# A change to a kernel

A Trainium2 kernel in raw Bass. Each change is traced through the code before it is run; then its result is given, and at the end why.

## The inputs

From the reference program:

~~~python
kernel_name = 'mk_prb_d2_jaxref_r4_91a37f'
~~~

The reference program's inputs, by name, type and shape:

~~~text
L0_attn_x: float32 [1, 4096, 256]
L0_attn_Wq: float32 [1024, 256]
L0_attn_Wk: float32 [1024, 256]
L0_attn_Wv: float32 [1024, 256]
L0_attn_Wo: float32 [256, 1024]
L0_attn_Wg: float32 [16, 256]
L0_attn_Wb: float32 [16, 256]
L0_attn_cq_w: float32 [1024, 1, 4]
L0_attn_cq_b: float32 [1024]
L0_attn_ck_w: float32 [1024, 1, 4]
L0_attn_ck_b: float32 [1024]
L0_attn_cv_w: float32 [1024, 1, 4]
L0_attn_cv_b: float32 [1024]
L0_ffn_router_w: float32 [16, 256]
L0_ffn_router_bias: float32 [16]
L0_ffn_up_proj: float32 [16, 256, 128]
L0_ffn_gate_proj: float32 [16, 256, 128]
L0_ffn_down_proj: float32 [16, 128, 256]
L0_ffn_sh_gate: float32 [256, 256]
L0_ffn_sh_up: float32 [256, 256]
L0_ffn_sh_down: float32 [256, 256]
L1_attn_Wq: float32 [256, 256]
L1_attn_bq: float32 [256]
L1_attn_Wk: float32 [256, 256]
L1_attn_bk: float32 [256]
L1_attn_Wv: float32 [256, 256]
L1_attn_bv: float32 [256]
L1_attn_Wo: float32 [256, 256]
L1_attn_bo: float32 [256]
L1_ffn_router_prob: float32 [4, 512, 4]
L1_ffn_norm_w: float32 [256]
L1_ffn_norm_b: float32 [256]
L1_ffn_q_w: float32 [256, 256]
L1_ffn_q_b: float32 [256]
L1_ffn_k_w: float32 [256, 256]
L1_ffn_k_b: float32 [256]
L1_ffn_v_w: float32 [256, 256]
L1_ffn_v_b: float32 [256]
L1_ffn_o_w: float32 [256, 256]
L1_ffn_o_b: float32 [256]
~~~

## The kernel

This version passes the check below. Parts that the changes do not touch are left out, as marked.

~~~python
from contextlib import ExitStack
import numpy as np
import concourse.bass as bass
from concourse import mybir
F32 = mybir.dt.float32
F16 = mybir.dt.float16
U32 = mybir.dt.uint32
ALU = mybir.AluOpType
ACT = mybir.ActivationFunctionType
AX = mybir.AxisListType
P = 128
T = 4096
D = 256
KC = D // P
NT = T // P
BLK = 512
NB = T // BLK
H0, KD = 16, 64
NPAIR = H0 * KD // P
C = 64
NCH = T // C
CPB = BLK // C
LEVELS = 6
TAPS = 4
NE, HID = 16, 128
# ... lines 26 to 37 left out
def shape_constants():
    p = np.arange(P)
    half, s = p // C, p % C
    t = np.arange(C)
# ... lines 42 to 74 left out
    at = 0
    for name, a in parts.items():
        CONST_COLS[name] = (at, at + a.shape[1])
        at += a.shape[1]
# ... lines 79 to 85 left out
def looped(nc, eng, count):
    return nc.Fori(0, count, engines=[eng.engine], hint_back_edge=True)
# ... lines 88 to 90 left out
    for (sem, _), value in zip(waits, values):
        eng.wait_ge(sem, value)
def phase_norm_router(nc, g, ctx):
    def sb(name, shape, dt=F32):
        return ctx.enter_context(nc.sbuf_tensor(name, shape, dt))
    def ps(name, shape):
        return ctx.enter_context(nc.psum_tensor(name, shape, F32))
    sems = []
    def sem(name):
        sems.append(ctx.enter_context(nc.semaphore(name)))
        return sems[-1]
    G = BLK // P
    x_all = sb("x_all", [P, NT, D])
    stats = sb("stats", [P, G, 6])
    mean_var = sb("mean_var", [P, G, 2])
    var_eps = sb("var_eps", [P, G])
# ... lines 107 to 115 stand in the diff
    top_f = sb("top_f", [P, G, 2])
    gap = sb("gap", [P, G])
    gap_e = sb("gap_e", [P, G])
    total = sb("total", [P, G])
    share = sb("share", [P, G])
    chosen = [sb(f"chosen{k}", [P, NT, NE]) for k in range(TOPK)]
    both = sb("both", [P, NT, NE])
    tile_sum = sb("tile_sum", [NT, NE])
    sum_before = sb("sum_before", [NT, NT, NE])
    n_tok = sb("n_tok", [NE, 1])
    above = sb("above", [NE, NT])
    n_tile = sb("n_tile", [NE, 1])
    n_tile_b = sb("n_tile_b", [NE, P])
# ... lines 129 to 132 left out
    late = sb("late_const", [P, CONSTANTS.shape[1] - EARLY_COLS])
    def late_c(name):
        return late[:, CONST_COLS[name][0] - EARLY_COLS:CONST_COLS[name][1] - EARLY_COLS]
    z_gates = sb("z_gates", [P, NCH, 2 * NPAIR])
    log_decay = sb("log_decay", [P, NCH, NPAIR])
    CPT = P // NPAIR
    sums_t = sb("sums_t", [P, NCH // CPT, P])
    z_abs = sb("z_abs", [P, NCH, NPAIR])
    z_exp = sb("z_exp", [P, NCH, NPAIR])
    z_ln = sb("z_ln", [P, NCH, NPAIR])
    b_exp = sb("b_exp", [P, NCH, NPAIR])
    p_xt = [ps(f"p_xt{n}", [P, 512]) for n in range(G)]
    p_logits = ps("p_logits", [P, 512])
# ... lines 146 to 152 stand in the diff
    logit_d, top_d, at_d, gap_d, gap_e_d = (sem(s) for s in ("logit_d", "top_d", "at_d", "gap_d", "gap_e_d"))
    wt_d, chosen_d, both_d = (sem(s) for s in ("wt_d", "chosen_d", "both_d"))
    tile_sum_d, tile_sum_s, sum_before_d, n_tok_d, n_tok_s, above_d, n_tile_d, n_tile_b_d = (
        sem(s) for s in ("tile_sum_d", "tile_sum_s", "sum_before_d", "n_tok_d", "n_tok_s", "above_d", "n_tile_d", "n_tile_b_d"))
    last_tile_d, last_tile_s, done_by_d, owner_d, owner_s, slot_mm, picked_d, slot_d, slot_s = (
        sem(s) for s in ("last_tile_d", "last_tile_s", "done_by_d", "owner_d", "owner_s", "slot_mm", "picked_d", "slot_d", "slot_s"))
    tail_v, tail_a = sem("tail_v"), sem("tail_a")
    cum_d, rows_d, sums_out = sem("cum_d"), sem("rows_d"), sem("sums_out")
    g.used_sems = sems
# ... lines 162 to 173 stand in the diff
        for dst, src in g.proj_loads:
            sp.dma_start(dst, src).then_inc(g.proj_in, 16)
        for dst, src in g.expert_loads:
            sp.dma_start(dst, src).then_inc(g.experts_in, 16)
        sp.wait_ge(tail_v, 6)
        for q in range(NCH // CPT):
            for h in range(2):
                sp.dma_start(g.sums_d[q * CPT:(q + 1) * CPT, h, :].rearrange("c (n t) -> c n t", t=C),
                             sums_t[:, q, h * C:(h + 1) * C]).then_inc(sums_out, 16)
        sp.wait_ge(rows_out, 16 * NB)
        sp.wait_ge(sums_out, 16 * 2 * (NCH // CPT))
# ... lines 185 to 192 stand in the diff
                v.bn_stats(stats[:, r, :], x_all[:, bass.ds(i * G + r, 1), :].rearrange("p a d -> p (a d)")).then_inc(stats_d, 1)
            for r in range(G):
                wait_apart(dve, g, (stats_d, i * G + (r + 1)))
                v.bn_aggr(mean_var[:, r, :], stats[:, r, :]).then_inc(mean_d, 1)
        def normalise(i):
            dve.wait_ge(rstd_d, i + 1)
            dve.wait_ge(xt_d, i * G)
            dve.wait_ge(rows_out, i * 16)
            for r in range(G):
                v.tensor_scalar(xn[:, r, :], x_all[:, bass.ds(i * G + r, 1), :].rearrange("p a d -> p (a d)"),
# ... lines 203 to 209 stand in the diff
            for r in range(G):
                v.max(top[:, r, :], logits[:, r, :]).then_inc(top_d, 1)
            dve.wait_ge(top_d, i * G + G)
            v.tensor_tensor(gap[:], top[:, :, 1], top[:, :, 0], ALU.subtract).then_inc(gap_d, 1)
            for r in range(G):
                v.max_index(top_at[:, r, :], top[:, r, :], logits[:, r, :]).then_inc(at_d, 1)
            dve.wait_ge(at_d, i * G + G)
            v.tensor_copy(top_f[:], top_at[:, :, 0:2]).then_inc(wt_d, 1)
            dve.wait_ge(gap_e_d, i + 1)
            v.tensor_scalar(total[:], gap_e[:], 1.0, None, ALU.add).then_inc(wt_d, 1)
            dve.wait_ge(wt_d, i * 5 + 2)
            v.reciprocal(share[:], total[:]).then_inc(wt_d, 1)
            dve.wait_ge(wt_d, i * 5 + 3)
            v.tensor_scalar(g.weight[:, bass.ds(i * G, G), 0], share[:], 0.5, None, ALU.mult).then_inc(wt_d, 1)
            dve.wait_ge(wt_d, i * 5 + 4)
            v.tensor_tensor(g.weight[:, bass.ds(i * G, G), 1], g.weight[:, bass.ds(i * G, G), 0], gap_e[:], ALU.mult).then_inc(wt_d, 1)
            for r in range(G):
                for k in range(TOPK):
                    v.tensor_scalar(chosen[k][:, bass.ds(i * G + r, 1), :].rearrange("p a e -> p (a e)"), g.c("iota"), top_f[:, r, k:k + 1], None,
# ... lines 229 to 239 stand in the diff
        v.tensor_tensor(both[:], chosen[0][:], chosen[1][:], ALU.add).then_inc(both_d, 1)
        zg, zb = z_gates[:, :, 0:NPAIR], z_gates[:, :, NPAIR:]
        dve.wait_ge(z_d, NB)
        v.scalar_tensor_tensor(z_abs[:], zg, -1.0, zg, ALU.mult, ALU.max).then_inc(tail_v, 1)
        dve.wait_ge(tail_a, 2)
        v.scalar_tensor_tensor(log_decay[:], zg, 0.0, z_ln[:], ALU.min, ALU.subtract).then_inc(tail_v, 1)
        dve.wait_ge(tail_a, 3)
        v.tensor_scalar(b_exp[:], b_exp[:], 1.0, None, ALU.add).then_inc(tail_v, 1)
        dve.wait_ge(tail_v, 3)
        v.reciprocal(g.beta[:], b_exp[:]).then_inc(tail_v, 1)
        def slots():
            dve.wait_ge(late_in, 32)
            dve.wait_ge(tile_sum_d, 1)
            v.tensor_copy(tile_sum[:], p_logits[0:NT, 0:NE]).then_inc(tile_sum_s, 1)
# ... lines 254 to 257 left out
            v.tensor_copy(n_tok[:], p_gates[0:NE, 0:1]).then_inc(n_tok_s, 1)
# ... lines 259 to 265 left out
            v.tensor_copy(last_tile[:], p_gates[0:NE, 4:5]).then_inc(last_tile_s, 1)
# ... lines 267 to 277 left out
            v.tensor_scalar(g.owner[:], p_gates[:, 8:8 + SLOT_TILES], NE - 1.0, None, ALU.min).then_inc(owner_s, 1)
# ... lines 279 to 284 left out
    def _(pool):
        po = nc.gpsimd
        po.memset(g.minus_half[:], -0.5).then_inc(eps_d, 1)
        with looped(nc, pool, NB) as i:
            wait_apart(pool, g, (xn_d, i * G), (mean_d, i * G + G))
            po.tensor_scalar(var_eps[:], mean_var[:, :, 1], EPS, None, ALU.add).then_inc(eps_d, 1)
            pool.wait_ge(eps_d, i + 2)
            po.tensor_tensor(rstd[:], var_eps[:], spread(g.minus_half[:], [P, G]), ALU.pow).then_inc(rstd_d, 1)
            wait_apart(pool, g, (stage_d, i * G + G))
            po.tensor_copy(g.xn_t[:, :, bass.ds(i * BLK, BLK)].rearrange("p c (r t) -> p c r t", r=G),
                           xn_t[:].rearrange("p r c t -> p c r t")).then_inc(kept_d, 1)
    @block.scalar
    def _(act):
        a = nc.scalar
        def stage(i):
            act.wait_ge(lin_d, i)
            act.wait_ge(kept_d, i)
            act.wait_ge(xn_d, i * G + G)
            for r in range(G):
                act.wait_ge(xt_d, i * G + (r + 1))
# ... lines 305 to 312 stand in the diff
        stage(0)
        with looped(nc, act, NB - 1) as i:
            exponential(i)
            stage(i + 1)
        exponential(NB - 1)
        act.wait_ge(tail_v, 1)
        a.activation(z_exp[:], z_abs[:], ACT.Exp, scale=-1.0).then_inc(tail_a, 1)
        act.wait_ge(tail_a, 1)
        a.activation(z_ln[:], z_exp[:], ACT.Ln, bias=1.0).then_inc(tail_a, 1)
        a.activation(b_exp[:], z_gates[:, :, NPAIR:], ACT.Exp, scale=-1.0).then_inc(tail_a, 1)
    @block.tensor
    def _(pe):
        te = nc.tensor
        pe.wait_ge(w_in, 48)
        pe.wait_ge(g.const_in, 16)
        def products(i):
            pe.wait_ge(stage_d, i * G)
            for r in range(G):
                pe.wait_ge(xn_d, i * G + (r + 1))
                for c in range(KC):
                    last = te.transpose(p_xt[r][:, c * P:(c + 1) * P], xn[:, r, c * P:(c + 1) * P], g.c("eye"))
                last.then_inc(xt_d, 1)
            pe.wait_ge(logit_d, i)
            pe.wait_ge(z_d, i)
# ... lines 337 to 360 stand in the diff
            te.matmul(p_slot[:], ones[0:NT, :], sum_before[:].rearrange("p r e -> p (r e)"), start=False, stop=False)
            pe.wait_ge(n_tile_d, 1)
            te.matmul(p_gates[0:NE, 4:5], late_c("experts_up_to")[0:NE, :], n_tile[:], start=True, stop=True).then_inc(last_tile_d, 1)
            pe.wait_ge(n_tile_b_d, 1)
            te.matmul(p_slot[:], n_tile_b[:], late_c("slots_before")[0:NE, :], start=False, stop=True).then_inc(slot_mm, 1)
            pe.wait_ge(done_by_d, 1)
            te.matmul(p_gates[:, 8:8 + SLOT_TILES], ones[0:NE, :], done_by[:], start=True, stop=True).then_inc(owner_d, 1)
        products(0)
        with looped(nc, pe, NB - 1) as i:
            products(i + 1)
        slots()
        pe.wait_ge(tail_v, 2)
        te.matmul(p_cum[:], g.c("running"), log_decay[:].rearrange("p c n -> p (c n)"), start=True, stop=True).then_inc(cum_d, 1)
# ... lines 374 to 377 left out
def phase_projections(nc, g, ctx):
    def sb(name, shape, dt=F32):
        return ctx.enter_context(nc.sbuf_tensor(name, shape, dt))
    sems = []
    def sem(name):
        sems.append(ctx.enter_context(nc.semaphore(name)))
        return sems[-1]
# ... lines 385 to 387 left out
    RING = 4
# ... lines 389 to 393 left out
    CPH = HB // (2 * C)
# ... lines 395 to 419 left out
    def _(sp):
        sp.dma_start(conv_w[:], g.given["conv_w"][:, :, :, :]).then_inc(conv_in, 16)
        sp.dma_start(conv_b[:], g.given["conv_b"][:, :, :]).then_inc(conv_in, 16)
        def store(n, p, h):
            sp.dma_start(g.couples_d["kqv"[n]][h * CPH:(h + 1) * CPH, :, p, :].rearrange("c k t -> k c t"),
                         conv_of(n, p)[:, h * HB:(h + 1) * HB].rearrange("k (c t) -> k c t", t=2 * C)).then_inc(stored[n], 16)
# ... lines 426 to 441 left out
    def _(pe):
        te = nc.tensor
# ... lines 444 to 451 left out
        for j, n, p in groups():
            for b in range(NB):
                u = j * NB + b
                if u >= RING:
                    pe.wait_ge(raw_d, u + 1 - RING)
                for c in range(KC):
                    last = te.matmul(p_proj[u % RING][:], g.proj_w_sb[:, n, c, p * P:(p + 1) * P], g.xn_t[:, c, b * BLK:(b + 1) * BLK],
# ... lines 459 to 463 left out
    def _(act):
# ... lines 465 to 483 left out
        for j, n, p in groups():
            for b in range(NB):
                u = j * NB + b
# ... lines 487 to 495 left out
                a.activation(raw[:, j % 2, HALO + b * BLK:HALO + (b + 1) * BLK], p_proj[u % RING][:], ACT.Copy).then_inc(raw_d, 1)
# ... lines 497 to 505 left out
    def _(dve):
# ... lines 507 to 512 left out
        def taps(j, n, p, h):
            dve.wait_ge(raw_d, j * NB + (h + 1) * (NB // HALVES))
# ... lines 515 to 538 left out
def phase_delta(nc, g, ctx):
    def sb(name, shape, dt=F32):
        return ctx.enter_context(nc.sbuf_tensor(name, shape, dt))
    def ps(name):
        return ctx.enter_context(nc.psum_tensor(name, [P, NPAIR, C], F32))
    sems = []
    def sem(name):
        sems.append(ctx.enter_context(nc.semaphore("d_" + name)))
        return sems[-1]
    def sem2(name):
        return [sem(f"{name}{x}") for x in range(2)]
    W = [P, NPAIR, C]
# ... lines 551 to 554 left out
    k_t, q_t, v_t = (sb(n, [P, 2, NPAIR, 2, C]) for n in ("k_t", "q_t", "v_t"))
    sums = sb("sums", [P, 2, NPAIR, C])
    wo = sb("wo", [P, NPAIR, D])
    diff = [sb(f"diff{x}", W) for x in range(2)]
    grow = sb("grow", [P, 4, NPAIR, C + 1])
    rel = sb("rel", [P, 4, NPAIR, C + 1])
    upper = [sb(f"upper{x}", W) for x in range(2)]
    k_g = sb("k_g", [P, 4, NPAIR, C])
    qk = sb("qk", [P, 4, NPAIR, C])
# ... lines 564 to 568 left out
    inv_fin = sb("inv_fin", [P, 4, NPAIR, C])
    k_row = sb("k_row", [P, 4, NPAIR, C])
# ... lines 571 to 575 left out
    o_t = sb("o_t", [P, 2, NPAIR, C])
# ... lines 577 to 595 left out
    def heads():
        for p in range(NPAIR):
            for h in range(2):
                yield p, slice(h * C, (h + 1) * C)
    def per_pair(t, c):
        return spread(t[:, bass.ds(c, 1), :].rearrange("p a n -> p (a n)").unsqueeze(2), W)
# ... lines 602 to 621 left out
    def couples(engine, one):
        for it in (-1, 0):
            one(fixed(engine, it), fixed(engine, it + 1), fixed(engine, it + 2))
        with looped(nc, engine, TRIPS) as i:
# ... lines 626 to 633 left out
    def _(sp):
        sp.dma_start(wo[:], g.given["wo_t"].rearrange("(n p) d -> p n d", p=P)).then_inc(wo_in, 16)
        def load(name, dst, n):
            src = g.couples_d[name][bass.ds(n.c, 1)].rearrange("a p n t -> p (a n) t")
            return sp.dma_start(dst[:, n.odd].rearrange("p n x t -> p n (x t)"), src)
        def load_keys(n):
            for x in range(2):
                for h in range(2):
                    sp.dma_start(sums[h * C:(h + 1) * C, x].rearrange("p n t -> p (n t)"),
                                 spread(g.sums_d[bass.ds(n.chunk[x], 1), h, :], [C, NPAIR * C])).then_inc(k_in[n.odd], 16)
            load("k", k_t, n).then_inc(k_in[n.odd], 16)
        def load_rows(n):
            if not n.first:
                sp.wait_ge(scattered[n.odd], n.emptied)
            sp.dma_start(rows[:, n.odd, :], g.xn_d[bass.ds(n.c * P, P), :]).then_inc(rows_in[n.odd], 16)
# ... lines 649 to 652 left out
        def one(post, pre, ahead):
            if ahead is None:
                return
            if post is not None:
                for x in range(2):
                    sp.wait_ge(row_d[x], post.now)
                    sp.wait_ge(kg_d[x], post.now)
                    sp.wait_ge(grow_d[x], post.now)
            if pre is not None:
                for x in range(2):
                    sp.wait_ge(diff_d[x], pre.now)
                    sp.wait_ge(grow_d[x], pre.now)
            load_keys(ahead)
            if post is not None:
                sp.wait_ge(res_d, post.ended[1])
            load("v", v_t, ahead).then_inc(v_in[ahead.odd], 16)
            if post is not None:
                sp.wait_ge(o_d, post.ended[1])
            load("q", q_t, ahead).then_inc(q_in[ahead.odd], 16)
            load_rows(ahead)
# ... lines 673 to 676 left out
    def _(pe):
        te = nc.tensor
# ... lines 679 to 738 left out
        def project(n, pairs):
# ... lines 740 to 742 left out
            for p in pairs:
                for x in range(2):
                    last = te.matmul(out[x * C:(x + 1) * C, 0:D], o_t[:, x, p, :], wo[:, p, :], start=p == 0, stop=p == NPAIR - 1)
# ... lines 746 to 794 left out
    def _(act):
# ... lines 796 to 813 left out
        def keep_residual(n, x):
            act.wait_ge(res_d, n.ended[x])
            a.activation(resid[:], p_a[:], ACT.Copy).then_inc(ress_d, 1)
        def keep_rows(n, x):
# ... lines 818 to 820 left out
            a.activation(k_row[:, n.ring[x]], p_pre[x][:], ACT.Copy).then_inc(rows_d[x], 1)
        def keep_outputs(n, x):
            act.wait_ge(proj_d, n.last)
            act.wait_ge(o_d, n.ended[x])
            a.activation(o_t[:, x], p_a[:], ACT.Copy).then_inc(ocp_d, 1)
        def one(post, pre, ahead):
            if post is not None:
                keep_residual(post, 0)
            if pre is not None:
                keep_rows(pre, 0)
                keep_rows(pre, 1)
            if post is not None:
                keep_outputs(post, 0)
            if post is not None:
                keep_residual(post, 1)
                keep_outputs(post, 1)
            if ahead is not None:
                for x in range(2):
                    grown(ahead, x)
                    related(ahead, x)
            if post is not None:
                act.wait_ge(proj_d, post.now)
                a.activation(g.attn_tok[:, bass.ds(post.c, 1), :].rearrange("p a d -> p (a d)"),
                             p_b[:].rearrange("p n t -> p (n t)")[:, 0:D], ACT.Copy).then_inc(tok_d, 1)
# ... lines 845 to 849 left out
    def _(dve):
# ... lines 851 to 855 left out
        def decays(n, x):
# ... lines 857 to 865 left out
            v.scalar_tensor_tensor(k_g[:, r], k_t[:, r // 2, :, r % 2, :], -1.0, grow[:, r, :, 0:C], ALU.mult, ALU.mult).then_inc(kg_d[x], 1)
# ... lines 867 to 901 left out
        def one(post, pre, ahead):
            if pre is not None:
                take_upper(pre, 0)
                take_upper(pre, 1)
                attention(pre, 0)
            if post is not None:
                take_updates(post, 0)
            if pre is not None:
                attention(pre, 1)
            if post is not None:
                take_state(post, 0)
            if pre is not None:
                mask_step(pre, 0, 1)
                mask_step(pre, 1, 1)
            for k in range(1, NL):
                if pre is not None:
                    for x in range(2):
                        add_low(pre, x, k)
                        add_up(pre, x, k)
                    if k == NL - 1 and ahead is not None:
                        decays(ahead, 0)
                    mask_step(pre, 0, k + 1)
                if post is not None and k in (1, 3):
                    (take_updates if k == 1 else take_state)(post, 1)
                if pre is not None:
                    mask_step(pre, 1, k + 1)
            if ahead is not None:
                decays(ahead, 1)
            if pre is not None:
                for x in range(2):
                    add_up(pre, x, NL)
# ... lines 933 to 936 left out
    def _(pool):
# ... lines 938 to 942 left out
        def decay_state(n, x):
            pool.wait_ge(state_d, n.ended[x])
            po.tensor_tensor(state_dec[:], state[:], spread(grow[:, n.ring[x], :, C:C + 1], W), ALU.mult).then_inc(sdec_d, 1)
        def scale_rel(n, x):
            pool.wait_ge(half_d[x], n.level[0])
            pool.wait_ge(rel_d[x], n.now)
            po.tensor_tensor(upper[x][:], rel[:, n.ring[x], :, 0:C], per_pair(g.beta, n.chunk[x]), ALU.mult).then_inc(relb_d[x], 1)
# ... lines 950 to 960 left out
        def decay_updates(n, x):
            pool.wait_ge(u_d, n.ended[x])
            po.tensor_tensor(u_dec[:], u[:], spread(rel[:, n.ring[x], :, C:C + 1], W), ALU.mult).then_inc(udec_d, 1)
# ... lines 964 to 968 left out
        def scatter(n):
            if not n.first:
                pool.wait_ge(scattered[n.odd], n.emptied)
            po.tensor_copy(place[:, n.odd, :], g.slot[:, bass.ds(n.c, 1), :].rearrange("p a k -> p (a k)")).then_inc(place_d, 1)
            wait_apart(pool, g, (place_d, n.now), (rows_in[n.odd], n.filled))
            for k in range(TOPK):
                po.indirect_dma_start(g.slots_d[:, :], bass.IndirectOffsetOnAxis(ap=place[:, n.odd, k:k + 1], axis=0),
                                      rows[:, n.odd, :], None).then_inc(scattered[n.odd], 16)
        def one(post, pre, ahead):
            if post is not None:
                decay_state(post, 0)
            if pre is not None:
                first_low(pre, 0)
                first_low(pre, 1)
            if post is not None:
                decay_updates(post, 0)
            if pre is not None:
                first_inverse(pre, 0)
                first_inverse(pre, 1)
            if pre is not None:
                grow_queries(pre, 0)
                grow_queries(pre, 1)
            if post is not None:
                decay_state(post, 1)
                decay_updates(post, 1)
                scatter(post)
            if ahead is not None:
                for x in range(2):
                    scale_rel(ahead, x)
# ... lines 998 to 1000 left out
def phase_experts(nc, g, ctx):
    def sb(name, shape, dt=F32):
        return ctx.enter_context(nc.sbuf_tensor(name, shape, dt))
    sems = []
    def sem(name):
        sems.append(ctx.enter_context(nc.semaphore("e_" + name)))
        return sems[-1]
    RING = 8
# ... lines 1009 to 1024 left out
    x_in = [sem(f"x_in{n}") for n in range(RING)]
# ... lines 1026 to 1028 left out
        sem(n) for n in ("xt", "xtc", "gu", "tanh", "silu", "glu", "ht", "htc", "dn", "y"))
# ... lines 1030 to 1035 left out
    def _(sp):
        def load(j):
            if j >= RING:
                sp.wait_ge(xt_d, j - RING + 1)
            sp.dma_start(x_tile[:, j % RING, :], g.slots_d[j * P:(j + 1) * P, :]).then_inc(x_in[j % RING], 16)
        for j in range(LEAD):
            load(j)
        pieces = [(down[:], g.given["down_w"].rearrange("e p d -> p e d"))]
        for c in range(KC):
            for half, w in ((slice(0, HID), "gate_p"), (slice(HID, 2 * HID), "up_w")):
                pieces.append((gate_up[:, c, :, half], g.given[w][:, c * P:(c + 1) * P, :].rearrange("e p h -> p e h")))
# ... lines 1047 to 1058 left out
    def _(pe):
        te = nc.tensor
        pe.wait_ge(g.experts_in, 16 * len(g.expert_loads))
        def shared_in(b):
            for u in range(2):
# ... lines 1064 to 1066 left out
                for p_n, w in ((p_gate, g.sh_gate_sb), (p_up, g.sh_up_sb)):
                    for c in range(KC):
                        last = te.matmul(p_n[u][:], w[:, c, u * P:(u + 1) * P], g.xn_t[:, c, b * BLK:(b + 1) * BLK], start=c == 0, stop=c == KC - 1)
# ... lines 1070 to 1081 left out
        for b in range(NB):
            if b + 1 < NB:
# ... lines 1084 to 1086 left out
        def one(x, gu, h, dn):
            if x is not None:
                if x >= 2:
                    pe.wait_ge(xtc_d, x - 1)
                pe.wait_ge(x_in[x % RING], (x // RING + 1) * 16)
                for c in range(KC):
                    last = te.transpose(p_x[x % 2][:, c * P:(c + 1) * P], x_tile[:, x % RING, c * P:(c + 1) * P], g.c("eye"))
                last.then_inc(xt_d, 1)
            if gu is not None:
                e = pe.value_load(g.owner[0:1, gu:gu + 1], min_val=0, max_val=NE - 1)
                pe.wait_ge(sglu_d, 2 * NB)
                if gu >= 2:
                    pe.wait_ge(glu_d, gu - 1)
                pe.wait_ge(xtc_d, gu + 1)
                for c in range(KC):
                    last = te.matmul(p_gu[gu % 2][:, 0:2 * HID], x_t[:, gu % 2, c, :], gate_up[:, c, bass.ds(e, 1), :].rearrange("p a n -> p (a n)"),
                                     start=c == 0, stop=c == KC - 1)
                last.then_inc(gu_d, 1)
            if h is not None:
                if h >= 2:
                    pe.wait_ge(htc_d, h - 1)
                pe.wait_ge(glu_d, h + 1)
                te.transpose(p_h[h % 2][:, 0:P], hidden[:, h % 2, :], g.c("eye")).then_inc(ht_d, 1)
            if dn is not None:
                e = pe.value_load(g.owner[0:1, dn:dn + 1], min_val=0, max_val=NE - 1)
                pe.wait_ge(sadd_d, 2 * NB)
                if dn >= 2:
                    pe.wait_ge(y_d, dn - 1)
                pe.wait_ge(htc_d, dn + 1)
                te.matmul(p_y[dn % 2][:, 0:D], hid_t[:, dn % 2, :], down[:, bass.ds(e, 1), :].rearrange("p a n -> p (a n)"),
                          start=True, stop=True).then_inc(dn_d, 1)
        staged(one)
    @block.scalar
    def _(act):
        a = nc.scalar
        for b in range(NB):
# ... lines 1123 to 1128 left out
        def one(x, gu, h, dn):
            if x is not None:
                if x >= 2:
                    act.wait_ge(gu_d, x - 1)
                act.wait_ge(xt_d, x + 1)
                a.activation(x_t[:, x % 2], p_x[x % 2][:, 0:D].rearrange("p (c t) -> p c t", c=KC), ACT.Copy).then_inc(xtc_d, 1)
            if gu is not None:
                if gu >= 2:
                    act.wait_ge(glu_d, gu - 1)
                act.wait_ge(gu_d, gu + 1)
                a.activation(act_h[:, gu % 2, :], p_gu[gu % 2][:, 0:HID], ACT.Tanh, scale=0.5).then_inc(tanh_d, 1)
            if dn is not None:
                if dn >= RING:
                    act.wait_ge(y_out[dn % RING], dn // RING * 16)
                act.wait_ge(dn_d, dn + 1)
                a.activation(y[:, dn % RING, :], p_y[dn % 2][:, 0:D], ACT.Copy).then_inc(y_d, 1)
        staged(one)
    @block.vector
    def _(dve):
# ... lines 1148 to 1163 left out
        for b in range(NB):
            if b + 1 < NB:
# ... lines 1166 to 1168 left out
        def one(x, gu, h, dn):
            if gu is not None:
                act_n = act_h[:, gu % 2, :]
                dve.wait_ge(tanh_d, gu + 1)
                v.scalar_tensor_tensor(act_n, act_n, 1.0, p_gu[gu % 2][:, 0:HID], ALU.add, ALU.mult).then_inc(silu_d, 1)
                if gu >= 2:
                    dve.wait_ge(ht_d, gu - 1)
                dve.wait_ge(silu_d, gu + 1)
                v.tensor_tensor(hidden[:, gu % 2, :], act_n, p_gu[gu % 2][:, HID:2 * HID], ALU.mult).then_inc(glu_d, 1)
            if h is not None:
                if h >= 2:
                    dve.wait_ge(dn_d, h - 1)
                dve.wait_ge(ht_d, h + 1)
                v.tensor_copy(hid_t[:, h % 2, :], p_h[h % 2][:, 0:P]).then_inc(htc_d, 1)
        staged(one)
def phase_second_norm(nc, g, ctx):
    def sb(name, shape, dt=F32):
        return ctx.enter_context(nc.sbuf_tensor(name, shape, dt))
    def ps(name):
        return ctx.enter_context(nc.psum_tensor(name, [P, 512], F32))
    sems = []
    def sem(name):
        sems.append(ctx.enter_context(nc.semaphore("s_" + name)))
        return sems[-1]
    NQK = 2 * KC
    x_in = sb("x_tile", [P, 2, D])
# ... lines 1195 to 1228 left out
    w_in, ready, pad_out = sem("w_in"), sem("ready"), sem("pad_out")
    cleared = sem("cleared")
    x_d = [sem(f"x_in{r}") for r in range(2)]
    routed_in = [sem(f"routed_in{r}") for r in range(2)]
    half_d, routed_d, x1_d, st1_d, mv1_d, ve1_d, rs1_d, xn1_d, st2_d, mv2_d, ve2_d, rs2_d, z_d = (
        sem(n) for n in ("half", "routed", "x1", "st1", "mv1", "ve1", "rs1", "xn1", "st2", "mv2", "ve2", "rs2", "z"))
    xnt_d, xns_d, zt_d, zs_d, kv_d, q_d, qk_d, v_d = (sem(n) for n in ("xnt", "xns", "zt", "zs", "kv", "q", "qk", "v"))
    kpre_d, vone_d, kmin_d, kexp_d, kf_d, sum_d, acc_d, qmin_d, qmax_d, qexp_d, qf_d = (
        sem(n) for n in ("kpre", "vone", "kmin", "kexp", "kf", "sum", "acc", "qmin", "qmax", "qexp", "qf"))
# ... lines 1238 to 1249 left out
    def steps(engine, one):
# ... lines 1251 to 1254 left out
        with looped(nc, engine, NT // 2 - 3) as i:
# ... lines 1256 to 1262 left out
    def _(sp):
        rows = "(c p) n -> p c n"
        for dst, src in ((kv_w[:], g.given["lin_kv_t"].rearrange(rows, p=P)), (q_w[:], g.given["lin_q_t"].rearrange(rows, p=P)),
                         (qk_w[:], g.given["nest_qk_t"].rearrange(rows, p=P)), (v_w[:], g.given["nest_v_t"].rearrange(rows, p=P)),
                         (kv_b[:], g.given["lin_kv_b"].partition_broadcast(P)), (v_b[:], g.given["nest_v_b"].partition_broadcast(P)),
                         (q_b[:], g.given["lin_q_b"][:, :]), (qk_b[:], g.given["nest_qk_b"][:, :]), (norm_wb[:], g.given["norm_wb"][:, :, :])):
            sp.dma_start(dst, src).then_inc(w_in, 16)
# ... lines 1270 to 1272 left out
        def load(n):
            sp.wait_ge(half_d, n.free)
            sp.dma_start(x_in[:, n.r, :], g.given["x"][bass.ds(n.t * P, P), :]).then_inc(x_d[n.r], 16)
        def one(ahead, a, b, c, d):
            if ahead is not None:
                load(ahead)
            if b is not None:
                wait_apart(sp, g, (base_d, b.t + 1))
                sp.dma_start(g.base_d[bass.ds(b.t * P, P), :], base[:, b.r, :]).then_inc(base_out[b.r], 16)
            if d is not None:
                wait_apart(sp, g, (qf_d, d.t + 1))
                sp.dma_start(g.lin_q_d[:, :, bass.ds(d.t * P, P)].rearrange("c p t -> p c t"), q_feat[:, d.r]).then_inc(q_out[d.r], 16)
                wait_apart(sp, g, (lo_d, d.t + 1))
                sp.dma_start(g.parts_d[:, :, bass.ds(d.t * P, P)].rearrange("n p t -> p n t"),
                             qk_parts[:, d.r].rearrange("p s n t -> p (s n) t")).then_inc(parts_out[d.r], 16)
# ... lines 1288 to 1295 left out
    def _(pool):
# ... lines 1297 to 1300 left out
        def fetch(t):
# ... lines 1302 to 1304 left out
            for k in range(TOPK):
                po.indirect_dma_start(share[:, r, k, :], None, g.y_d[:, :], bass.IndirectOffsetOnAxis(ap=g.slot[:, t, k:k + 1], axis=0)
# ... lines 1307 to 1327 left out
        for s in range(NT + 3):
# ... lines 1329 to 1335 left out
            if a is not None:
                root(a, 1, mv2_d, ve2_d, rs2_d, z_d)
# ... lines 1338 to 1341 left out
    def _(pe):
        te = nc.tensor
        pe.wait_ge(w_in, 16 * LOADS)
        def turn(b):
# ... lines 1346 to 1352 left out
            pe.wait_ge(z_d, t + 1)
# ... lines 1354 to 1390 left out
        def one(ahead, a, b, c, d):
            if d is not None:
                sums(d)
            if c is not None:
                linear(c)
                nested_values(c)
            if b is not None:
                turn(b)
            if c is not None:
                nested_queries_keys(c)
        steps(pe, one)
    @block.scalar
    def _(act):
# ... lines 1404 to 1411 left out
        def keep_turned(b):
# ... lines 1413 to 1415 left out
            a_.activation(xn1_t[:, r], p_xn[:, 0:D].rearrange("p (c t) -> p c t", c=KC), ACT.Copy).then_inc(xns_d, 1)
            wait_apart(act, g, (qk_d, b.free), (zt_d, t + 1))
            for c in range(KC):
                last = a_.activation(z_t[:, r, c, :], p_z[:, c * P:(c + 1) * P], ACT.Identity,
                                     bias=norm_t[:, 1, c, bass.ds(t, 1)], scale=norm_t[:, 0, c, bass.ds(t, 1)])
            last.then_inc(zs_d, 1)
        def high(n):
# ... lines 1423 to 1430 left out
            a_.activation(qk_parts[:, r, 0], qk_f[:, r], ACT.Copy).then_inc(hi_d, 1)
        def low(d):
            act.wait_ge(rest_d, d.t + 1)
            a_.activation(qk_parts[:, d.r, 1], qk_rest[:, d.r], ACT.Copy).then_inc(lo_d, 1)
        def one(ahead, a, b, c, d):
            if c is not None:
                key_exp(c)
            if d is not None:
                low(d)
            if c is not None:
                query_exp(c)
            if b is not None:
                keep_turned(b)
            if c is not None:
                high(c)
        steps(act, one)
    @block.vector
    def _(dve):
        v = nc.vector
        dve.wait_ge(w_in, 16 * LOADS)
# ... lines 1451 to 1459 left out
        def residual(a):
# ... lines 1461 to 1463 left out
            v.tensor_tensor(x1[:, r, :], x_in[:, r, :], g.attn_tok[:, bass.ds(t, 1), :].rearrange("p a d -> p (a d)"), ALU.add).then_inc(half_d, 1)
            dve.wait_ge(routed_in[r], a.uses * 32 + 32)
            for k, (done, ready) in enumerate(((half_d, routed_d), (routed_d, x1_d))):
                dve.wait_ge(done, t + 1)
                v.scalar_tensor_tensor(x1[:, r, :], share[:, r, k, :], g.weight[:, bass.ds(t, 1), k], x1[:, r, :], ALU.mult, ALU.add).then_inc(ready, 1)
# ... lines 1469 to 1481 left out
        def nested(a):
# ... lines 1483 to 1485 left out
            v.tensor_scalar(z[:, r, :], xn1[:, r, :], mean_var[:, r, 1, 0:1], rstd[:, r, 1:2], ALU.subtract, ALU.mult).then_inc(z_d, 1)
# ... lines 1487 to 1505 left out
        def values(n):
            t = n.t
            dve.wait_ge(v_d, t + 1)
            v.tensor_tensor(g.v_one[:, bass.ds(t, 1), :, 0:3:2, :].rearrange("p a n h d -> p (a n) h d"),
# ... lines 1510 to 1517 left out
        def one(ahead, a, b, c, d):
            if a is not None:
                residual(a)
            if d is not None:
                sums(d)
            if c is not None:
                keys_values(c)
            if a is not None:
                normed(a)
            if c is not None:
                queries(c)
            if a is not None:
                nested(a)
            if c is not None:
                values(c)
        steps(dve, one)
def phase_attention(nc, g, ctx):
    def sb(name, shape, dt=F32):
        return ctx.enter_context(nc.sbuf_tensor(name, shape, dt))
    sems = []
    def sem(name):
        sems.append(ctx.enter_context(nc.semaphore("a_" + name)))
        return sems[-1]
# ... lines 1541 to 1547 left out
    HALF = P // 2
# ... lines 1549 to 1578 left out
    nest_ob = sb("nest_ob", [P, KC, NB, D])
    bias = sb("bias", [P, D])
    nest_b = sb("nest_b", [P, D])
    bias_b = sb("bias_b", [P, NB, D])
# ... lines 1583 to 1588 left out
    w_in, cleared, ready = sem("w_in"), sem("cleared"), sem("ready")
# ... lines 1590 to 1592 left out
        sem(n) for n in ("s", "exp", "pv", "mm", "red", "max", "neg", "row", "rowc"))
    o_d, num_d, inv_d, attn_d = sem("o"), sem("num"), sem("inv"), sem("attn")
    lq_in, base_in, dens_d, dene_d, denr_d, nums_d, lin_d, fin_d, bb_d, out_d, out_out = (
        sem(n) for n in ("lq_in", "base_in", "dens", "dene", "denr", "nums", "lin", "fin", "bb", "out", "out_out"))
    LOADS = 6
    READY = 3 * NB + sum(D >> (b * EX // NB) < D for b in range(NB)) + 2 * KC
# ... lines 1599 to 1601 left out
    def blocks(engine, one):
        one(0, None)
        with looped(nc, engine, NB - 1) as i:
# ... lines 1605 to 1613 left out
    def _(sp):
        def load_queries(b, p):
            for hh in range(2):
                c, at = place(2 * p + hh)
                for n, part in enumerate((0, 0, 1)):
                    sp.dma_start(queries[n * DF:(n + 1) * DF, p, hh, :],
                                 g.parts_d[part * 2 * KC + c, at:at + DF, bass.ds(b * BLK, BLK)]).then_inc(q_in[p], 16)
        for p in range(HP):
            load_queries(0, p)
            for h in (2 * p, 2 * p + 1):
                c, at = place(h)
                for n, part in enumerate((0, 1, 0)):
                    sp.dma_start(keys[n * DF:(n + 1) * DF, h, :], g.parts_d[part * 2 * KC + KC + c, at:at + DF, 0:T]).then_inc(keys_in[p], 16)
            if p == 0:
                for dst, src in ((lin_o[:], g.given["lin_o_t"].rearrange("(c p) n -> p c n", p=P)),
                                 (nest_o[:], g.given["nest_o_t"].rearrange("(c p) n -> p c n", p=P)),
                                 (bias[:], g.given["lin_o_b"].partition_broadcast(P)), (nest_b[:], g.given["nest_o_b"].partition_broadcast(P))):
                    sp.dma_start(dst, src).then_inc(w_in, 16)
        def store(b):
            sp.wait_ge(out_d, b * SUB + SUB)
            sp.dma_start(g.out[bass.ds(b * BLK, BLK), :].rearrange("(s p) d -> p s d", p=P), out[:]).then_inc(out_out, 16)
        def one(b, before):
            sp.wait_ge(nums_d, b * KC)
            sp.dma_start(lin_q[:], g.lin_q_d[:, :, bass.ds(b * BLK, BLK)].rearrange("c p t -> p c t")).then_inc(lq_in, 16)
            for p in range(HP):
                sp.wait_ge(s_d, (b * HP + p + 1) * NKT)
                load_queries(b + 1, p)
                if p == 0:
                    if before is not None:
                        store(before)
                    sp.wait_ge(out_d, b * SUB)
                    sp.dma_start(base[:], g.base_d[bass.ds(b * BLK, BLK), :].rearrange("(s p) d -> p s d", p=P)).then_inc(base_in, 16)
        blocks(sp, one)
        store(NB - 1)
        sp.wait_ge(out_out, 16 * NB)
    @block.gpsimd
    def _(pool):
# ... lines 1651 to 1655 left out
        pool.wait_ge(w_in, 64)
        pool.wait_ge(cleared, 3)
        keep = g.c("keep").rearrange("p (c e) -> p c e", c=KC)
        for b in range(NB):
            e = b * EX // NB
# ... lines 1661 to 1670 left out
        def normalise(n, p):
            for hh in range(2):
                c, at = place(2 * p + hh)
# ... lines 1674 to 1676 left out
                po.tensor_tensor(attn[at:at + DF, c, :], o_num[DEN[hh], :], o_inv[DEN[hh], :], ALU.mult).then_inc(attn_d, 1)
        def one(b, before):
            for p in range(HP):
                if p == 0:
                    if before is not None:
                        normalise(before * HP + (HP - 1), HP - 1)
                    pool.wait_ge(attn_d, b * HF)
                    pool.wait_ge(base_in, b * 16 + 16)
                    po.tensor_tensor(base[:], base[:], spread(bias_b[:, bass.ds(b, 1), :], [P, SUB, D]), ALU.add).then_inc(bb_d, 1)
                    pool.wait_ge(bb_d, b + 1)
                    pool.wait_ge(fin_d, b * SUB)
                else:
                    normalise(b * HP + (p - 1), p - 1)
        blocks(pool, one)
        normalise(NB * HP - 1, HP - 1)
    @block.tensor
    def _(pe):
        te = nc.tensor
        def max_product(n, p, k):
# ... lines 1696 to 1698 left out
            for x in range(2):
                at = sub * P + x * HALF
                last = te.matmul(p_m[k % 2][x * HALF:(x + 1) * HALF, :], queries[0:ROW, p, hh, at:at + HALF],
# ... lines 1702 to 1719 left out
        def final(b, s):
# ... lines 1721 to 1726 left out
            for c in range(KC):
                last = te.matmul(p_f[:, 0:D], attn[:, c, s * P:(s + 1) * P], nest_ob[:, c, bass.ds(b, 1), :].rearrange("p a d -> p (a d)"),
# ... lines 1729 to 1740 left out
        def one(b, before):
            for p in range(HP):
# ... lines 1743 to 1746 left out
                for j in range(NKT):
                    pe.wait_ge(exp_d, n * NKT + (j - 1) if before is not None or p > 0 or j > 0 else 0)
                    for hh in range(2):
                        for x in range(2):
                            at = j * P + x * HALF
                            last = te.matmul(p_s[j % 2][x * HALF:(x + 1) * HALF, hh, :], keys[0:KR, 2 * p + hh, at:at + HALF], queries[0:KR, p, hh, :],
# ... lines 1753 to 1791 left out
        for hh in range(2):
            values(NB * HP - 1, HP - 1, NKT - 1, hh)
        for s in range(SUB):
            final(NB - 1, s)
    @block.scalar
    def _(act):
        a = nc.scalar
        def copy_rows(n, p):
            act.wait_ge(row_d, n + 1)
            for hh in range(2):
                a.activation(queries[ROW:KR, p, hh, :], p_f[ROW_AT[hh]:ROW_AT[hh] + 1, :], ACT.Copy).then_inc(rowc_d, 1)
        copy_rows(0, 0)
        def take_nums(n):
            act.wait_ge(attn_d, n * 2)
            act.wait_ge(o_d, n + 1)
            for hh in range(2):
                a.activation(o_num[DEN[hh], :], o_raw[NUM[hh], :], ACT.Copy).then_inc(num_d, 1)
        def one(b, before):
            for p in range(HP):
                n = b * HP + p
                for j in range(NKT):
                    act.wait_ge(pv_d, n * NKT + (j - 1) if before is not None or p > 0 or j > 0 else 0)
                    act.wait_ge(s_d, n * NKT + (j + 1))
                    a.activation(prob[:, j % 2], p_s[j % 2][:], ACT.Exp, scale=SCORE_SCALE).then_inc(exp_d, 1)
                    if j == 1 and p > 0:
                        take_nums(b * HP + (p - 1))
                    elif j == 1 and before is not None:
                        take_nums(before * HP + (HP - 1))
                    if j == NKT - 2:
                        copy_rows(n + 1, (p + 1) % HP)
        blocks(act, one)
        take_nums(NB * HP - 1)
    @block.vector
    def _(dve):
# ... lines 1826 to 1893 left out
        last = NB * HP - 1
# ... lines 1895 to 1897 left out
        for s in range(SUB):
            add_base(NB - 1, s)
# ... lines 1900 to 1908 left out
def build(nc, shapes):
    g = Shared()
    g.given = {name: nc.dram_tensor(name, shape, F32, kind="ExternalInput").ap() for name, shape in shapes.items()}
    g.const_d = g.given["constants"]
    g.out = nc.dram_tensor("out", (T, D), F32, kind="ExternalOutput").ap()
    g.couples_d = {n: nc.dram_tensor(f"{n}_d", (NCH // 2, P, NPAIR, 2 * C), F32, kind="Internal").ap() for n in "kqv"}
    g.sums_d = nc.dram_tensor("sums_d", (NCH, 2, NPAIR * C), F32, kind="Internal").ap()
# ... lines 1916 to 1921 left out
    with ExitStack() as whole:
        def sb(name, shape, dt=F32):
            return whole.enter_context(nc.sbuf_tensor(name, shape, dt))
        until_norm = whole.enter_context(ExitStack())
        g.xn_t = until_norm.enter_context(nc.sbuf_tensor("xn_t_all", [P, KC, T], F32, side="right"))
# ... lines 1927 to 1938 left out
        with ExitStack() as until_sum:
            def sb3(name, shape):
                return until_sum.enter_context(nc.sbuf_tensor(name, shape, F32))
# ... lines 1942 to 1944 left out
            g.expert_loads = [(g.sh_gate_sb[:], g.given["sh_gate_t"].rearrange(rows, p=P)), (g.sh_up_sb[:], g.given["sh_up_t"].rearrange(rows, p=P)),
                              (g.sh_down_sb[:], g.given["sh_down_t"].rearrange(rows, p=P))]
            with nc.sbuf_tensor("proj_w_sb", [P, 3, KC, H0 * KD], F32) as g.proj_w_sb:
                g.proj_loads = [(g.proj_w_sb[:, n], g.given[w].rearrange(rows, p=P)) for n, w in enumerate(("wk_t", "wq_t", "wv_t"))]
# ... lines 1949 to 1969 left out
def lay_out(inputs):
    a = {k: np.asarray(v) for k, v in inputs.items()}
    out = {"x": a["L0_attn_x"][0], "constants": CONSTANTS}
    out["router_wt"] = a["L0_ffn_router_w"].T
# ... lines 1974 to 1976 left out
    out["gate_wt"] = np.concatenate([wg.transpose(2, 1, 0), wb.transpose(2, 1, 0)], 2)
# ... lines 1978 to 2006 left out
~~~

## The check

Each version is built for the chip and then run in the instruction-level simulator with its race detector on. The run must end, and the outputs must be finite and agree with the reference within bounds. A version can fail by a data race, a semaphore race, a deadlock, NaN or inf, wrong values, a read of memory that it has not written, or a refusal by the build. The simulator fills memory that was never written with NaN and refuses most reads of bytes that still belong to an earlier tile. The race detector takes semaphore waits and drains, with what follows from them, as order. Queue order serves between TensorE's matmuls and transposes, except in the row-tile case below; on another engine it does not order a compute instruction's write after an earlier compute instruction's read, whatever the distance. It also counts as data races, when nothing orders them, two engines on one PSUM bank and 32-partition quadrant, reads included; two matmuls from different row tiles of one tiling mode into one bank and quadrant; and two Pool instructions in which different Q7 cores both read or both write the same 16 partitions, the cores being counted from each operand's start partition. A wait on an engine's compute instruction covers its earlier compute instructions. Most reads of SBUF or PSUM bytes last written under another tensor's name are refused, padding included.

## Change 1, to the kernel above

~~~diff
--- before.py
+++ after.py
@@ -107,9 +107,10 @@
     rstd = sb("rstd", [P, G])
     xn = sb("xn", [P, G, D])
     xn_t = sb("xn_t", [P, G, KC, P])
-    router_w = sb("router_w", [P, KC, NE])
     router_b = sb("router_b", [P, NE])
-    gate_w = sb("gate_w", [P, KC, 2, 2 * NPAIR])
+    GATES = 2 * NPAIR
+    WIDE = NE + 2 * GATES
+    lin_w = sb("lin_w", [P, KC, WIDE])
     logits = sb("logits", [P, G, NE])
     top = sb("top", [P, G, 8])
     top_at = sb("top_at", [P, G, 8], U32)
@@ -146,7 +147,7 @@
     p_gates = ps("p_gates", [P, 512])
     p_slot = ps("p_slot", [P, 512])
     p_cum = ps("p_cum", [P, 512])
-    x_in, w_in, rows_out = sem("x_in"), sem("w_in"), sem("rows_out")
+    x_first, x_in, w_in, rows_out = sem("x_first"), sem("x_in"), sem("w_in"), sem("rows_out")
     late_in = sem("late_in")
     stats_d, mean_d, eps_d, rstd_d, xn_d = (sem(s) for s in ("stats_d", "mean_d", "eps_d", "rstd_d", "xn_d"))
     xt_d, stage_d, kept_d, lin_d, z_d = (sem(s) for s in ("xt_d", "stage_d", "kept_d", "lin_d", "z_d"))
@@ -162,12 +163,15 @@
     block = ctx.enter_context(nc.Block())
     @block.sync
     def _(sp):
+        def load_x(q):
+            return sp.dma_start(x_all[:, q * 8:(q + 1) * 8, :], g.given["x"].rearrange("(t p) d -> p t d", p=P)[:, q * 8:(q + 1) * 8, :])
+        load_x(0).then_inc(x_first, 16)
         sp.dma_start(g.const[:], g.const_d[:, 0:EARLY_COLS]).then_inc(g.const_in, 16)
-        sp.dma_start(router_w[:], g.given["router_wt"].rearrange("(c p) e -> p c e", p=P)).then_inc(w_in, 16)
+        sp.dma_start(lin_w[:, :, 0:NE], g.given["router_wt"].rearrange("(c p) e -> p c e", p=P)).then_inc(w_in, 16)
         sp.dma_start(router_b[:], g.given["router_bias"].partition_broadcast(P)).then_inc(w_in, 16)
-        sp.dma_start(gate_w[:], g.given["gate_wt"].rearrange("(c p) h n -> p c h n", p=P)).then_inc(w_in, 16)
-        for q in range(4):
-            sp.dma_start(x_all[:, q * 8:(q + 1) * 8, :], g.given["x"].rearrange("(t p) d -> p t d", p=P)[:, q * 8:(q + 1) * 8, :]).then_inc(x_in, 16)
+        sp.dma_start(lin_w[:, :, NE:], g.given["gate_wt"].rearrange("(c p) h n -> p c (h n)", p=P)).then_inc(w_in, 16)
+        for q in range(1, 4):
+            load_x(q).then_inc(x_in, 16)
         wide = CONST_COLS["slots_before"][0]
         sp.dma_start(late[:, 0:wide - EARLY_COLS], g.const_d[:, EARLY_COLS:wide]).then_inc(late_in, 16)
         sp.dma_start(late[0:NT, wide - EARLY_COLS:], g.const_d[0:NT, wide:]).then_inc(late_in, 16)
@@ -185,8 +189,7 @@
     @block.vector
     def _(dve):
         v = nc.vector
-        dve.wait_ge(x_in, 64)
-        dve.wait_ge(w_in, 48)
+        dve.wait_ge(x_first, 16)
         dve.wait_ge(g.const_in, 16)
         def statistics(i):
             for r in range(G):
@@ -203,7 +206,7 @@
                                 mean_var[:, r, 0:1], rstd[:, r:r + 1], ALU.subtract, ALU.mult).then_inc(xn_d, 1)
         def add_bias(i):
             dve.wait_ge(lin_d, i + 1)
-            v.tensor_tensor(logits[:], p_logits[:, 0:G * NE].rearrange("p (r e) -> p r e", r=G),
+            v.tensor_tensor(logits[:], p_logits[:, 0:G * WIDE].rearrange("p (r e) -> p r e", r=G)[:, :, 0:NE],
                             spread(router_b[:].unsqueeze(1), [P, G, NE]), ALU.add).then_inc(logit_d, 1)
         def route(i):
             wait_apart(dve, g, (logit_d, i + 1))
@@ -229,11 +232,16 @@
                                     ALU.is_equal).then_inc(chosen_d, 1)
         statistics(0)
         normalise(0)
-        with looped(nc, dve, NB - 1) as i:
+        dve.wait_ge(w_in, 48)
+        def one(i):
             statistics(i + 1)
             add_bias(i)
             normalise(i + 1)
             route(i)
+        one(0)
+        dve.wait_ge(x_in, 48)
+        with looped(nc, dve, NB - 2) as i:
+            one(i + 1)
         add_bias(NB - 1)
         route(NB - 1)
         dve.wait_ge(chosen_d, NT * TOPK)
@@ -305,8 +313,12 @@
                 a.activation(xn_t[:, r], p_xt[r][:, 0:D].rearrange("p (c t) -> p c t", c=KC), ACT.Copy).then_inc(stage_d, 1)
             act.dma_start(g.xn_d[bass.ds(i * BLK, BLK), :].rearrange("(r p) d -> p r d", p=P), xn[:]).then_inc(rows_out, 16)
             act.wait_ge(lin_d, i + 1)
-            a.activation(z_gates[:, bass.ds(i * CPB, CPB), :], p_gates[:, 0:CPB * 2 * NPAIR].rearrange("p (c n) -> p c n", c=CPB),
-                         ACT.Copy).then_inc(z_d, 1)
+            for q in range(P // C):
+                for h in range(2):
+                    at = NE + h * GATES
+                    last = a.activation(z_gates[h * C:(h + 1) * C, bass.ds(i * CPB, CPB), :].rearrange("p (r q) n -> p r q n", r=G)[:, :, q, :],
+                                        p_logits[q * C:(q + 1) * C, 0:G * WIDE].rearrange("p (r e) -> p r e", r=G)[:, :, at:at + GATES], ACT.Copy)
+            last.then_inc(z_d, 1)
         def exponential(i):
             act.wait_ge(gap_d, i + 1)
             a.activation(gap_e[:], gap[:], ACT.Exp).then_inc(gap_e_d, 1)
@@ -337,24 +349,18 @@
             for r in range(G):
                 pe.wait_ge(stage_d, i * G + (r + 1))
                 for c in range(KC):
-                    te.matmul(p_logits[:, r * NE:(r + 1) * NE], xn_t[:, r, c, :], router_w[:, c, :], start=c == 0, stop=c == KC - 1)
-                for q in range(P // C):
-                    at = (r * (P // C) + q) * 2 * NPAIR
-                    for h in range(2):
-                        for c in range(KC):
-                            last = te.matmul(p_gates[h * C:(h + 1) * C, at:at + 2 * NPAIR], xn_t[:, r, c, q * C:(q + 1) * C],
-                                             gate_w[:, c, h, :], start=c == 0, stop=c == KC - 1)
+                    last = te.matmul(p_logits[:, r * WIDE:(r + 1) * WIDE], xn_t[:, r, c, :], lin_w[:, c, :], start=c == 0, stop=c == KC - 1)
             last.then_inc(lin_d, 1)
         def slots():
             ones = late_c("ones")
             pe.wait_ge(late_in, 32)
             pe.wait_ge(both_d, 1)
             pe.wait_ge(logit_d, NB)
+            pe.wait_ge(z_d, NB)
             for e in range(NE):
                 last = te.matmul(p_logits[0:NT, e:e + 1], both[:, :, e], ones[:, 0:1], start=True, stop=True)
             last.then_inc(tile_sum_d, 1)
             te.matmul(p_slot[:], late_c("before"), both[:].rearrange("p r e -> p (r e)"), start=True, stop=False)
-            pe.wait_ge(z_d, NB)
             pe.wait_ge(tile_sum_s, 1)
             te.matmul(p_gates[0:NE, 0:1], tile_sum[:], ones[0:NT, 0:1], start=True, stop=True).then_inc(n_tok_d, 1)
             pe.wait_ge(sum_before_d, 1)
~~~

### Trace

1. The hunks in order.
- `router_w` and `gate_w` merge into `lin_w` [128, 2, WIDE]; GATES = 16, WIDE = 16 + 32 = 48.
- New semaphore `x_first`.
- SP: quarter 0 of `x_all` loads first on `x_first`, quarters 1 to 3 on `x_in`; two DMAs fill `lin_w`.
- DVE opening waits on `x_first` 16 instead of `x_in` 64 and `w_in` 48.
- `add_bias` reads `p_logits[:, 0:192]`, columns 0:16 of each 48.
- DVE loop: `w_in` wait moved, trip 0 peeled, `x_in` 48 awaited, NB − 2 trips.
- ACT `stage`: the gate copy reads `p_logits` instead of `p_gates`, in four activations.
- PE `products`: one 48-column matmul per (r, c); gate matmuls removed.
- PE `slots`: the `z_d` wait moves above the writes to `p_logits`.

2. Loads of `x_all`. Does DVE read a tile before it lands? G = 4, NB = 8, NT = 32. `load_x(0)` fills tiles 0 to 7. `statistics(0)` and `normalise(0)` read tiles 0 to 3; `one(0)` runs `statistics(1)` and `normalise(1)` on tiles 4 to 7. `dve.wait_ge(x_first, 16)` covers them, with one DMA on that semaphore. The loop starts with `one(1)`, tiles 8 to 11, behind `dve.wait_ge(x_in, 48)`; three DMAs give 48, the full count. The last trip, i = 5, is `one(6)`, tiles 28 to 31. Then `add_bias(7)` and `route(7)` follow. All eight blocks are visited, each after its data.

3. Weights. `w_in` still gets three DMAs, 48 in all. `pe.wait_ge(w_in, 48)` covers `lin_w`. DVE needs only `router_b`, first read in `add_bias(0)` inside `one(0)`, after the moved `dve.wait_ge(w_in, 48)`. The two DMAs write disjoint columns 0:16 and 16:48 for both c, so `lin_w` is fully written. `gate_wt` flattened as `(h n)` is 2 × 16 = 32 wide, matching `NE:`. Column 16 + 16h + n is gate n of half h, which equals `at = NE + h * GATES`.

4. Matmuls. For r = 0 to 3 the output is columns 0:48, 48:96, 96:144, 144:192 of `p_logits`, 768 bytes, inside one bank. Does `start` of group r + 1 spoil group r? The groups run one after another: c = 0 starts, c = 1 accumulates, then the next r. The Trainium skill, "PSUM — Partial Sum Buffer", states that a first matmul clears bits, not data, so finished sums remain. Contraction is over all 128 partitions, a single row tile. `last.then_inc(lin_d, 1)` sits on the final matmul, once per block.

5. Values of the gate copy. Formerly `z_gates[h*64 + s, i*8 + r*2 + q, n]` held token q*64 + s of tile r against `gate_w[:, c, h, n]`. Now `p_logits[q*64 + s, r*48 + 16 + 16h + n]` holds that product. The output view `p (r q) n` indexed at q selects chunk r*2 + q on partitions h*64 onward. The mapping agrees, and the four copies cover both halves and all eight chunks. Shapes are [64, 4, 16] on each side, fp32, PSUM to SBUF on ScalarE. For q ≠ h the input and output start at different partitions, 0 against 64; whether the build accepts this for ScalarE the Trainium skill does not say. `a.activation(o_num[DEN[hh], :], o_raw[NUM[hh], :], ...)` suggests such moves exist, though `DEN` and `NUM` are defined in lines left out. This remains a small build risk.

6. PE writes against the readers. Can block i + 1 overwrite `p_logits` under a reader? `products(i)` has `pe.wait_ge(logit_d, i)` and `pe.wait_ge(z_d, i)` before its matmuls. For i = 1 both `add_bias(0)` and the four copies of `stage(0)` are complete; `z_d` rides on the last copy, and a wait on it covers the earlier three. For i = 7 both values are 7. In `slots`, `logit_d` 8 and `z_d` 8 now precede the writes to `p_logits[0:NT, e:e + 1]`. DVE's later read of `p_logits[0:NT, 0:NE]` waits on `tile_sum_d`, which follows those waits. The write side is ordered throughout.

7. The two readers against each other. Before the change DVE read bank `p_logits` and ACT read bank `p_gates`. Now both read `p_logits`. What orders them?
- DVE: `dve.wait_ge(lin_d, i + 1)`, then `tensor_tensor` on all 128 partitions.
- ACT: `act.wait_ge(lin_d, i + 1)`, then copies from partitions 0:64 and 64:128.

Block 0 by hand, ACT side. `stage(0)` waits `lin_d` 0, `kept_d` 0, `xn_d` 4, `xt_d` 1 to 4, then `lin_d` 1. `xn_d` 4 comes from `normalise(0)`, before `add_bias(0)`. `xt_d` and `lin_d` 1 come from `products(0)`, whose waits on `logit_d` and `z_d` are at value 0. Nothing there follows from `logit_d` 1, so ACT does not wait for DVE's read.

DVE side. Before `add_bias(0)` come `statistics(0)`, `normalise(0)`, the `w_in` wait and `statistics(1)`. `normalise(0)` waits `rstd_d` 1, `xt_d` 0, `rows_out` 0. `statistics(1)` waits on `stats_d` through `wait_apart`, whose head is left out; its printed tail only issues the waits passed to it. The first DVE wait on `z_d` is `dve.wait_ge(z_d, NB)`, after the loop. `lin_d` 1 follows from ACT's `stage_d` increments, which precede the gate copies. So DVE does not wait for ACT's read either.

8. A middle and the last block. For i = 3, `lin_d` 4 implies `z_d` 3 and `logit_d` 3, the previous block's reads only. `exponential(2)` waits `gap_d` 3, from `route(2)`, which DVE issues before `add_bias(3)`. `normalise(3)` waits `rows_out` 48, from DMAs issued before `lin_d` 3 is awaited. For i = 7 both engines are released by `lin_d` 8 alone. In every block the two reads are unordered. The columns are disjoint (0:16 against 16:48 of each 48), yet the bank and all four quadrants are shared. The same PSUM page warns that a ScalarE read with a VectorE read on one bank and quadrant collides even on disjoint columns, and the check counts reads. This is a PSUM bank conflict, first in block 0.

9. Remaining places. The moved `z_d` wait needs `stage(7)`, which depends on `products(7)`, issued before `slots`, so no cycle arises. `p_gates` is now first written in `slots`; the printed reads at columns 0:1, 4:5 and 8 onward each have a `start=True` matmul on those columns. Whether `x_first` joins the clearing is settled by `sem` appending to `sems` and `g.used_sems = sems`. SBUF use is unchanged: 2 × 16 + 2 × 32 = 2 × 48 floats. The peeled trip leaves per-block increments as they were.

10. Weighing. Loads, counts, indices and the PE-side waits hold. A refusal of the partition-shifted copy would come earliest but has no support in the printed lines. The conflict between `add_bias(0)` and the gate copies of `stage(0)` on `p_logits` has no ordering on any schedule, since both hang on `lin_d` 1 only. The version is expected to fail with a data race.

Verdict before the run: it fails with a data race (chance of passing: 4 in 100).

### Result

The version failed with a data race.

~~~text
PsumBankConflict: PSUM bank conflict (core 0): Activation READ(p_logits) and the earlier DVE READ(p_logits) both use PSUM bank 4, partitions 0-31, and nothing orders them: the earlier instruction is DVE instruction #21 and engine Activation is only synchronized with DVE instructions through #12.
Prior Instruction I-140 : DVE TensorTensor wait:S[lin_d]>=1 out=[dt.float32@logits_set:[[64, 128], [1, 64]]] in=[dt.float32@p_logits_set:[[512, 128], [48, 4], [1, 16]], dt.float32@router_b_set:[[16, 128], [0, 4], [1, 16]]] op=AluOpType.add  update:S[logit_d]++1
Current Instruction I-471 : ACT Activation wait:S[lin_d]>=1 out=[dt.float32@z_gates_set:[[1024, 64], [32, 4], [1, 16]]] in=[dt.float32@p_logits_set+16:[[512, 64], [48, 4], [1, 16]], 0, 1, 0] func=ActivationFunctionType.Copy 
~~~

## Trying a fix

Step 7 found this fault: DVE's `add_bias(0)` read (I-140) and ACT's first gate copy (I-471) share bank 4, partitions 0-31, after only `lin_d` 1. ACT needs `logit_d` at `i + 1` before its copies; `products` already orders the next block's reads.

~~~diff
--- before.py
+++ after.py
@@ -314,4 +314,5 @@
             act.dma_start(g.xn_d[bass.ds(i * BLK, BLK), :].rearrange("(r p) d -> p r d", p=P), xn[:]).then_inc(rows_out, 16)
             act.wait_ge(lin_d, i + 1)
+            act.wait_ge(logit_d, i + 1)
             for q in range(P // C):
                 for h in range(2):
~~~

Each gate copy now follows that block's `add_bias`, while `pe.wait_ge(z_d, i)` orders the next one after the copies. A cycle is the new risk: `add_bias(i)` needs `route(i - 1)`, whose `gap_e_d` comes from `exponential(i - 1)`, issued before `stage(i)`; `rows_out` and `stage_d` also come before the new wait. Block 0 needs only loads, statistics and `lin_d` 1. No count changes. A fault hidden later remains possible, but passing is likely. Chance of passing: 90 in 100.

The patched version passed the check.

The run confirms that one added wait clears the check; the patched version was not run on a chip. The patch cures the fault. It gives up the overlap of the gate copies with `add_bias`, so they also wait for the DVE work queued ahead of it.

## Why change 1 failed

The deciding rule stands in the check and in the Trainium skill, "PSUM — Partial Sum Buffer": two engines on one bank and quadrant collide, reads included. Before the change ACT read the gates from `p_gates`, another bank, which kept the readers apart. A chip can be affected too: that page reports status 1004 and mostly wrong data for colliding readers when the reads overlap in time; no chip run was made.

The trace in hindsight. Steps 7 and 8 decided it, and they hold. Step 8's count of `rows_out` 48 stands on recount: it takes the DMAs of stages 0 to 2, each issued before that stage awaits `lin_d` at `i + 1`. The doubt of step 5 is settled for the build and simulator: the patched version keeps the partition-shifted copies and passes. Step 5 leaned on `DEN` and `NUM`, step 7 on the head of `wait_apart`, all left out.

To carry over. When two matmul outputs are merged into one PSUM bank, list every engine that reads the bank and check that waits, direct or through other engines, order the readers that share a 32-partition quadrant; a shared wait on the producer does not order a ScalarE read against a VectorE read, even on disjoint columns.
